# A change to a kernel

A Trainium2 kernel in raw Bass. Each change is traced through the code before it is run; then its result is given, and at the end why.

## The inputs

The reference program's inputs, by name, type and shape:

~~~text
x: float32 [6250, 64]
src: int32 [200000]
dst: int32 [200000]
edge_attr_16: float32 [200000, 16]
edge_attr_32: float32 [200000, 32]
L0_gnn_msg_w1: float32 [3, 144, 64]
L0_gnn_msg_b1: float32 [3, 64]
L0_gnn_msg_w2: float32 [3, 64, 64]
L0_gnn_msg_b2: float32 [3, 64]
L0_gnn_upd_w: float32 [3, 128, 64]
L0_gnn_upd_b: float32 [3, 64]
L1_gnn_W_f: float32 [160, 64]
L1_gnn_b_f: float32 [64]
L1_gnn_W_s: float32 [160, 64]
L1_gnn_b_s: float32 [64]
L1_gnn_gamma: float32 [64]
L1_gnn_beta: float32 [64]
L3_gnn_u: float32 [256, 64]
L3_gnn_W1: float32 [96, 128]
L3_gnn_b1: float32 [128]
L3_gnn_W2: float32 [192, 64]
L3_gnn_b2: float32 [64]
~~~

## The kernel

This version passes the check below. Parts that the changes do not touch are left out, as marked.

~~~python
from contextlib import ExitStack, contextmanager
import concourse.bass as bass
from concourse import mybir
F32 = mybir.dt.float32
I32 = mybir.dt.int32
BF16 = mybir.dt.bfloat16
FP16 = mybir.dt.float16
FP8 = mybir.dt.float8e4
ALU = mybir.AluOpType
ACT = mybir.ActivationFunctionType
AX = mybir.AxisListType.X
P = 128
# ... lines 13 to 24 left out
RUNS = (E + (GT - 1) * NW * NW) // GT
NG = -(-(RUNS + NW * (P - 1)) // P)
NG += -NG % 8
NS = NG * GE
NRUN = NG * P
# ... lines 30 to 42 left out
RUN_DST, RUN_THERE = GT * E32, GT * E32 + GT
# ... lines 44 to 46 left out
assert NW % WC == 0 and NG <= 4 * P
# ... lines 48 to 50 left out
def build(nc, x, src, dst, ea16, ea32, w1, b1, w2, b2, wu, bu, wf, bf, ws, bs, gamma, beta, v1_in, c1, v2, c2, out):
    ctx = ExitStack()
    def sb(name, shape, dt=F32):
        return ctx.enter_context(nc.sbuf_tensor(name, shape, dt))
    stage_sems = [[]]
    def sem(name):
        stage_sems[-1].append(nc.alloc_semaphore(name))
        return stage_sems[-1][-1]
# ... lines 59 to 66 left out
    with ctx:
# ... lines 68 to 70 left out
        src_hots = dram("src_hots", [NG * P, GE // 2], BF16)
        src_e32_t = dram("src_e32_t", [NG * P, P])
        src_hots_t = dram("src_hots_t", [NG * P, GE // 2], BF16)
        src_e_t = dram("src_e_t", [P * NG // 2, P])
        dst_hots = dram("dst_hots", [NG * P, GE], BF16)
        dst_hots_t = dram("dst_hots_t", [NG * P, GE // 2], BF16)
        dst_wide = dram("dst_wide", [NG // 2 * P, GE])
        spread_f = dram("spread_f", [NRUN, GT * D])
        base_row = [dram(f"base_row{k}", [1, 4 * P]) for k in range(2)]
        window_row = [dram(f"window_row{k}", [1, 4 * P], I32) for k in range(2)]
        X = sb("X", [P, NW, D])
        iota_f = sb("iota_f", [P, P])
        iota_b = sb("iota_b", [P, P], BF16)
        ident = sb("ident", [P, P])
        ident_b = sb("ident_b", [P, P], BF16)
        upper = sb("upper", [P, P])
        ones = sb("ones", [P, P])
        bins = sb("bins", [P, NW])
        valid = sb("valid", [P, 1])
# ... lines 90 to 96 stand in the diff
        wupd = sb("wupd", [P, 2, LAYERS, D])
        we = sb("we", [E16, LAYERS, D])
        wm2 = sb("wm2", [D, LAYERS, D])
        we_diag = sb("we_diag", [P, LAYERS, 8 * D])
        wm2_diag = sb("wm2_diag", [P, LAYERS, 2 * D])
        biases = sb("biases", [P, 3 * LAYERS, D])
        gate_bias = sb("gate_bias", [P, 2, D])
        gb = sb("gb", [P, 2, D])
        wgate = sb("wgate", [P, 4 * D])
# ... lines 106 to 121 left out
        small_i = sb("small_i", [P, NW], I32)
        banks = [ctx.enter_context(nc.psum_tensor(f"bank{i}", [P, 512], F32)) for i in range(7)]
        bank_bf = ctx.enter_context(nc.psum_tensor("bank_bf", [P, 1024], BF16))
        turn = sem("turn")
        ids_in = sem("ids_in")
# ... lines 127 to 133 left out
        def rolling(eng, steps, width, last_lag, tick):
            lead = -(-(width + last_lag) // width)
            whole = steps // width
            def at(i, k):
                def part(lag):
                    s = i * width + (k - lag)
                    if isinstance(i, int) and not 0 <= s < steps:
                        return None
                    return (k - lag) % width, s, i * width + (k - lag + 1), i + ((k - lag) // width + 1)
# ... lines 143 to 145 left out
            with eng.Fori(lead, whole) as i:
                for k in range(width):
                    tick(at(i, k))
            for t in range(whole * width, steps + last_lag):
                tick(at(t // width, t % width))
        def at_least(eng, s, value, scale=1):
            if isinstance(value, int) and value <= 0:
                return
            eng.wait_ge(s, value * scale)
# ... lines 155 to 164 left out
        b2left = kept.enter_context(nc.sbuf_tensor("b2left", [1, 2, LAYERS, 8 * D], F32))
# ... lines 166 to 170 left out
        keys_i = [ob(f"keys_i{o}", [P, C], I32) for o in range(2)]
        windows = ob("windows", [P, C], I32)
        win_rep = ob("win_rep", [P, C, 2, 4], BF16)
        both_f = ob("both_f", [P, C, 2])
        both_i = ob("both_i", [P, C, 2], I32)
        hots = [ob(f"hots{k}", [P, 2 * OC, WB], BF16) for k in range(4)]
        counts = ob("counts", [WB, 2, NW])
        counts_i = ob("counts_i", [NW, 2, NW], I32)
# ... lines 179 to 181 left out
        chunks_i = ob("chunks_i", [NW, 2], I32)
# ... lines 183 to 189 left out
        before = ob("before", [P, 4, NW])
        win4 = ob("win4", [P, 2, 4])
        base4 = ob("base4", [P, 2, 4])
        win4_i = ob("win4_i", [P, 2, 4], I32)
# ... lines 194 to 196 left out
        def window_hots(dve, to, first):
            cols = iota_b[:, 0:WB].rearrange("p (a q r) -> p a q r", a=1, r=4).broadcast_to([P, 2 * OC, WB // 4, 4])
            keys = win_rep[:, bass.ds(first, OC), :, :].rearrange("p c o (a r) -> p (c o) a r", a=1)
# ... lines 200 to 220 left out
        with ExitStack() as stack:
            ids_i = stack.enter_context(nc.sbuf_tensor("ids_i", [P, P], I32))
            block = stack.enter_context(nc.Block())
            @block.gpsimd
            def _(pool):
                pool.iota(ids_i[:], pattern=[[1, P]], base=0, channel_multiplier=0).then_inc(iota_ready, 1)
                pool.iota(group_ids[:].bitcast(I32), pattern=[[1, 4]], base=0, channel_multiplier=4).then_inc(iota_ready, 1)
# ... lines 228 to 311 left out
            def _(dve):
# ... lines 313 to 320 left out
                then(dve, dve.tensor_copy(small[:, 0, 0:4], group_ids[:].bitcast(I32)))
# ... lines 322 to 411 left out
        def centre_weights(dve):
# ... lines 413 to 431 left out
            for q in range(3):
# ... lines 433 to 437 left out
                rest = b2left[:, q, :, :].rearrange("p l (a f) -> p l a f", a=8)
                then(dve, dve.tensor_tensor(rest, left, piece, ALU.subtract))
                left = rest
# ... lines 441 to 455 left out
        def sort_edges():
# ... lines 457 to 460 left out
            slots = [sorting(f"slots{h}", [P, OC], I32) for h in range(WS)]
# ... lines 462 to 467 left out
            there_i = sorting("there_i", [P, OC], I32)
# ... lines 469 to 486 left out
            with nc.Block() as block:
                @block.sync
                def _(sp):
                    def load(h, i):
                        at_least(sp, copied[h], 3 * i)
                        cols = bass.ds((WS * i + h) * OC, OC)
# ... lines 493 to 517 left out
                def _(act):
                    def fill_dst(chunk):
                        act.dma_start(by_dst[0:P * FILL_RUNS * NFILL, :].rearrange("(p r) f -> p r f", p=P)[
                            :, bass.ds(chunk * FILL_RUNS, FILL_RUNS), :], fill_runs[:]).then_inc(filled_dst, 16)
# ... lines 522 to 728 left out
        def move_runs():
# ... lines 730 to 751 left out
            s = {n: sem(f"move_{n}") for n in ("ids", "past", "here", "noted", "targets", "aimed", "next", "own", "key",
# ... lines 753 to 760 left out
            with nc.Block() as block:
                @block.sync
                def _(sp):
                    def tick(part):
                        if p := part(0):
# ... lines 766 to 772 left out
                            sp.dma_start(rec[h][:], runs_in[:, bass.ds(MG * st, MG), :]).then_inc(rec_in[h], 16)
# ... lines 774 to 844 left out
                def _(pool):
                    for h in range(W):
                        pool.memset(run[h][:, :, RUN_DST:], 0.0).then_inc(s["blank"], 1)
                    pool.iota(ids_i[:], pattern=[[P, MG]], base=NRUN, channel_multiplier=1).then_inc(s["ids"], 1)
                    pool.iota(own_i[:], pattern=[[1, MG]], base=0, channel_multiplier=NG).then_inc(s["ids"], 1)
# ... lines 850 to 865 left out
                def _(dve):
                    dve.wait_ge(s["ids"], 2)
# ... lines 868 to 870 left out
                    def tick(part):
                        if p := part(0):
# ... lines 873 to 880 left out
                            dve.tensor_copy(here[:], rec[h][:, :, HERE].bitcast(I32)).then_inc(s["here"], 1)
                            at_least(dve, moved[h], 16 * MG * (nth - 1))
                            dve.tensor_copy(run[h][:, :, RUN_THERE].bitcast(I32), own[k][:]).then_inc(s["noted"], 1)
# ... lines 884 to 929 left out
        UG = 4
        WU = 4
# ... lines 932 to 945 left out
        def spread_edges(l):
# ... lines 947 to 954 left out
            with ExitStack() as stack:
# ... lines 956 to 967 left out
                def _(sp):
                    def tick(part):
                        if p := part(0):
                            h, st, n, nth = p
                            at_least(sp, s["expanded"], 4 * (n - WU))
                            sp.dma_start(hot_of[h][:].bitcast(BF16).rearrange("p (g j) n -> p g (j n)", g=UG),
                                         hots[:, bass.ds(UG * st, UG), :]).then_inc(hot_in[h], 16)
                            sp.dma_start(e_of[h][:], e_rows[:, bass.ds(UG // 2 * st, UG // 2), :]).then_inc(hot_in[h], 16)
# ... lines 976 to 1002 left out
                def _(pool):
                    def tick(part):
                        if p := part(0):
                            h, st, n, nth = p
                            w = window_ids(mybir.EngineType.Pool, 1, UG * st, UG)
                            at_least(pool, s["expanded"], 4 * (n - WU))
                            for g in range(UG):
                                pool.tensor_copy(near_of[h][:, g, :, :], NEAR_FAR[:, bass.ds(w[g], 1), 1, :, :]
                                                 .rearrange("p a q f -> p (a q) f")).then_inc(s["near"], 1)
                    rolling(pool, steps, WU, 0, tick)
                @block.scalar
                def _(act):
                    def tick(part):
                        if p := part(1):
                            h, st, n, nth = p
                            at_least(act, written[h], 16 * (nth - 1))
                            for r in (0, 1):
                                act.wait_ge(s["expanded"], 4 * (n - 1) + r + 1)
                                act.activation(pair_rows(h, r), quad(h, r), ACT.Copy).then_inc(s["act_out"], 1)
                        if p := part(2):
                            h, st, n, nth = p
                            act.wait_ge(s["act_out"], 2 * n)
                            act.wait_ge(s["dve_out"], 2 * n)
                            act.dma_start(rows[:, bass.ds(UG * st, UG), :],
                                          rows_of[h][:].rearrange("p k (g f) -> p (k g) f", g=2)).then_inc(written[h], 16)
# ... lines 1028 to 1032 left out
                    def tick(part):
                        if p := part(1):
                            h, st, n, nth = p
                            at_least(dve, written[h], 16 * (nth - 1))
                            for r in (2, 3):
                                dve.wait_ge(s["expanded"], 4 * (n - 1) + r + 1)
                                dve.tensor_copy(pair_rows(h, r), quad(h, r)).then_inc(s["dve_out"], 1)
                    rolling(dve, steps, WU, 1, tick)
        def mpnn_pass(l):
            steps = NG // 2
# ... lines 1043 to 1048 left out
            gather_ids = lb("gather_ids", [P, 2 * WA], I32, 2)
# ... lines 1050 to 1055 left out
            SPLIT = GT
            rest = lb("rest", [P, SPLIT, D], F32, 2)
# ... lines 1058 to 1061 left out
            s = {n: sem(f"{n}_l{l}") for n in (
                "key", "hot", "turned", "hot_t", "near", "z", "square1", "sum1", "relu", "relu_turned", "relu_t", "v_ps",
                "square2", "sum2", "root", "rec", "message", "rest", "piece2", "hot_wide", "acc_ps", "acc_first", "acc_added", "ids", "sized", "at")}
# ... lines 1065 to 1080 left out
            def wide_row(st):
                return wides[:, bass.ds(st, 1), :]
# ... lines 1083 to 1095 left out
            with nc.Block() as block:
                @block.sync
                def _(sp):
                    def tick(part):
                        if first and (p := part(0)) and p[0] % 2 == 0:
                            h, st, n, nth = p
                            at_least(sp, s["key"], n + 1 - WB8)
                            sp.dma_start(rec[h // 2][:], slot_rows[0][:, bass.ds(2 * st, 4), :]).then_inc(rec_in[h // 2], 16)
                        if first and (p := part(4)) and p[0] % 2 == 1:
                            h, st, n, nth = p
                            sp.wait_ge(s["hot"], n)
                            sp.dma_start(hots[:, bass.ds(2 * (st - 1), 4), :],
                                         state[:, (h - 1) * TILE:(h + 1) * TILE].bitcast(BF16).rearrange("p (g s) -> p g s", g=4)
                                         ).then_inc(kept[h // 2], 16)
                        if first and (p := part(4)):
                            h, st, n, nth = p
                            sp.wait_ge(s["hot_t"], n)
                            sp.dma_start(hots_t[:, bass.ds(2 * st, 2), :], packed(hot_t[h % WA])).then_inc(kept_t[h], 16)
                        if not first and (p := part(0)):
                            h, st, n, nth = p
                            at_least(sp, s["near"], n - WA)
                            sp.dma_start(packed(hot_t[h % WA]), hots_t[:, bass.ds(2 * st, 2), :]).then_inc(hot_t_in[h % WA], 16)
                        if p := part(0):
# ... lines 1119 to 1121 left out
                            for g in range(2):
                                sp.dma_start(near_of[h % WA][:, g, :], NEAR_FAR[:, bass.ds(w[g], 1), 0, :, :]
                                             .rearrange("p a q f -> p (a q f)")).then_inc(near_of_in[h % WA], 16)
                        if first and (p := part(7)) and p[0] % 2 == 1:
                            h, st, n, nth = p
                            sp.wait_ge(s["hot_wide"], n)
                            sp.dma_start(wides[:, bass.ds(st - 1, 2), :],
                                         wide_pair[h % WA // 2][:].rearrange("p a j n -> p a (j n)")).then_inc(kept_wide[h % WA // 2], 16)
                        if not first and (p := part(4)):
                            h, st, n, nth = p
                            at_least(sp, s["acc_ps"], n - WB8)
                            sp.dma_start(hot[h][:, 0:GT, :].rearrange("p (a j) n -> p a (j n)", a=1),
                                         hots[:, bass.ds(2 * st, 1), :]).then_inc(hot_in[h], 16)
                        if not first and (p := part(7)):
                            h, st, n, nth = p
                            at_least(sp, s["acc_ps"], n - WA)
# ... lines 1138 to 1147 left out
                def _(pool):
                    def take_ids(k, first_step):
                        pool.tensor_copy(gather_ids[k][:], run_ids[:, bass.ds(2 * first_step, 2 * WA)]).then_inc(s["ids"], 1)
# ... lines 1151 to 1156 left out
                    def tick(part):
                        if p := part(0):
                            h, st, n, nth = p
                            if h % WA == 0:
                                pool.wait_ge(s["ids"], 2 * nth - (h < WA))
# ... lines 1162 to 1164 left out
                        if first and (p := part(6)):
                            h, st, n, nth = p
                            pool.wait_ge(s["hot"], n)
                            at_least(pool, s["acc_ps"], n - WA)
# ... lines 1169 to 1171 left out
                        if p := part(8):
                            h, st, n, nth = p
                            pool.wait_ge(s["message"], n)
                            at_least(pool, s["acc_ps"], n - 2)
                            pool.tensor_tensor(rest[h % 2][:], m[h % WA][:, 0:SPLIT, :], top(m[h % WA])[:, 0:SPLIT, :],
                                               ALU.subtract).then_inc(s["rest"], 1)
                        if p := part(0):
                            h, st, n, nth = p
                            if h % WA == WA - 1 and not (isinstance(st, int) and st + 1 >= steps):
                                take_ids(1 - h // WA, st + 1)
                            pool.sem_inc(turn, 1)
                            gather(h, 1)
                        if p := part(8):
                            h, st, n, nth = p
                            pool.wait_ge(s["rest"], n)
                            pool.tensor_tensor(piece2[h % 2][:], rest[h % 2][:], top(rest[h % 2]),
                                               ALU.subtract).then_inc(s["piece2"], 1)
                    if first:
                        pool.wait_ge(ids_in, 16)
                    take_ids(0, 0)
                    rolling(pool, steps, WB8, 8, tick)
                @block.vector
                def _(dve):
# ... lines 1195 to 1197 left out
                    def tick(part):
# ... lines 1199 to 1208 left out
                        if first and (p := part(2)):
                            h, st, n, nth = p
                            dve.wait_ge(s["key"], n)
                            at_least(dve, s["acc_ps"], n - WB8)
# ... lines 1213 to 1224 left out
                        if p := part(10):
                            h, st, n, nth = p
                            w = window_ids(mybir.EngineType.DVE, 0, 2 * st, 2)
                            dve.wait_ge(s["acc_ps"], n)
                            for g in range(2):
                                row = ACC[:, bass.ds(w[g], 1), :].rearrange("p a f -> p (a f)")
# ... lines 1231 to 1237 left out
                        if p := part(8):
                            h, st, n, nth = p
                            dve.wait_ge(s["rec"], n + WA)
                            at_least(dve, s["acc_ps"], n - WA)
# ... lines 1242 to 1246 left out
                def _(act):
                    act.preload_act_table_set("sqrt_and_friends")
                    def tick(part):
# ... lines 1250 to 1273 left out
                        if p := norms(part):
                            h, k, n = p
                            act.wait_ge(s["sized"], WA)
                            act.wait_ge(s["sum1"], min(k, steps) if isinstance(k, int) else k)
# ... lines 1278 to 1287 left out
                def _(pe):
                    def segment_sums(part):
                        if p := part(10):
# ... lines 1291 to 1299 left out
                            rows = (top(m[h % WA]), top(rest[h % 2]), piece2[h % 2][:])
# ... lines 1301 to 1307 left out
                            last.then_inc(s["acc_ps"], 1)
# ... lines 1309 to 1351 left out
                            last.then_inc(s["v_ps"], 1)
                        if first and (p := part(2)):
                            h, st, n, nth = p
                            pe.wait_ge(s["hot"], n)
                            at_least(pe, s["hot_t"], n - 1)
                            for t in range(2 * GT):
                                last = pe.transpose(BO[:, t * P:(t + 1) * P], hot[h][:, t, :], ident_b[:])
                            last.then_inc(s["turned"], 1)
                    rolling(pe, steps, WB8, 10, tick)
# ... lines 1361 to 1367 stand in the diff
            update, normed, gate = l > 0, l in (0, LAYERS), l == LAYERS
            width = 2 * D
            LU, LA, LN = 1, 2, 3 if update else 0
            LT = LN + 1 if normed else LA + 1
            LB = LT + 1
            last_lag = LB + 2
            weight = wgate if gate else wtab
            near_w, far_w = (wgate[:, 0:width], wgate[:, width:]) if gate else (wtab[:, l, :], None)
            bias = gate_bias[:].rearrange("p k f -> p (k f)") if gate else table_bias[:, l, :, :].rearrange("p k f -> p (k f)")
            with ExitStack() as stack:
# ... lines 1378 to 1393 left out
                h_ps, acc_ps, up_ps = banks[0][:], banks[1][:], banks[2:4]
# ... lines 1395 to 1421 left out
                def _(pe):
# ... lines 1423 to 1437 left out
                    def tick(part):
# ... lines 1439 to 1457 left out
                        if update and (i := part(0)) is not None:
# ... lines 1459 to 1461 left out
                            turn(acc_ps, ACC, i).then_inc(s["acc_turned"], 1)
# ... lines 1463 to 1470 left out
                def _(act):
                    def tick(part):
                        if update and (i := part(LU)) is not None:
                            at, nw = windows_of(i)
                            cols, deep = (nw + 1) // 2, min(nw, 2) * D
                            for side, ps, turned, done in ((h_t, h_ps, "h_turned", "h_t"), (acc_t, acc_ps, "acc_turned", "acc_t")):
# ... lines 1477 to 1524 left out
                def _(dve):
# ... lines 1526 to 1587 left out
                    if gate:
# ... lines 1589 to 1591 left out
                        then(dve, dve.scalar_tensor_tensor(out=own_runs[:], in0=own_part[:], scalar=float(NG), in1=own_runs[:],
# ... lines 1593 to 1632 left out
        def arrived(eng, dma_sems, h, nth, parts=1):
            eng.wait_ge(dma_sems[h], nth * 16 * parts)
        def spread_gate():
            steps = NG // UG
# ... lines 1637 to 1642 left out
            with ExitStack() as stack:
# ... lines 1644 to 1656 left out
                def _(sp):
                    def tick(part):
                        if p := part(0):
                            h, st, n, nth = p
                            at_least(sp, s["expanded"], UG * (n - WU))
                            sp.dma_start(hot_of[h][:].bitcast(BF16).rearrange("p (g j) n -> p g (j n)", g=UG),
                                         hots_t[:, bass.ds(UG * st, UG), :]).then_inc(hot_in[h], 16)
                    rolling(sp, steps, WU, 0, tick)
                @block.tensor
                def _(pe):
                    def tick(part):
                        if p := part(1):
                            h, st, n, nth = p
                            arrived(pe, hot_in, h, nth)
                            for g in range(UG):
                                pe.wait_ge(s["near"], UG * (n - 1) + g + 1)
                                at_least(pe, s["dve_out" if g % 2 else "act_out"], 2 * (n - 3) + g // 2 + 1)
                                pe.sem_inc(s["at"], 1)
                                for j in range(GT):
                                    for q in range(3):
                                        last = pe.matmul(quads[UG * (h % 2) + g][:, 2 * D * j:2 * D * (j + 1)],
                                                         lhsT=hot_of[h][:, g * GT + j, :],
                                                         rhs=near_of[h % 2][:, g, q, :],
                                                         start=q == 0, stop=q == 2)
                                last.then_inc(s["expanded"], 1)
                    rolling(pe, steps, WU, 1, tick)
                @block.gpsimd
                def _(pool):
                    def tick(part):
                        if p := part(0):
                            h, st, n, nth = p
                            w = window_ids(mybir.EngineType.Pool, 0, UG * st, UG)
                            at_least(pool, s["expanded"], UG * (n - 2))
                            for g in range(UG):
                                pool.tensor_copy(near_of[h % 2][:, g, :, :], GATEB[:, bass.ds(w[g], 1), :, :]
                                                 .rearrange("p a q f -> p (a q) f")).then_inc(s["near"], 1)
                    rolling(pool, steps, WU, 0, tick)
                @block.scalar
                def _(act):
                    def tick(part):
                        if p := part(1):
                            h, st, n, nth = p
                            at_least(act, written[h], 16 * (nth - 1))
                            for g in range(0, UG, 2):
                                act.wait_ge(s["expanded"], UG * (n - 1) + g + 1)
                                act.activation(rows_of[h][:, g, :], quads[UG * (h % 2) + g], ACT.Copy).then_inc(s["act_out"], 1)
                        if p := part(2):
                            h, st, n, nth = p
                            act.wait_ge(s["act_out"], 2 * n)
                            act.wait_ge(s["dve_out"], 2 * n)
                            act.dma_start(rows[:, bass.ds(UG * st, UG), :], rows_of[h][:]).then_inc(written[h], 16)
# ... lines 1708 to 1712 left out
                    def tick(part):
                        if p := part(1):
                            h, st, n, nth = p
                            at_least(dve, written[h], 16 * (nth - 1))
                            for g in range(1, UG, 2):
                                dve.wait_ge(s["expanded"], UG * (n - 1) + g + 1)
                                dve.tensor_copy(rows_of[h][:, g, :], quads[UG * (h % 2) + g]).then_inc(s["dve_out"], 1)
                    rolling(dve, steps, WU, 1, tick)
        def gate_pass():
            steps = NG // 2
            s = {n: sem(f"gate_{n}") for n in (
                "ids", "near", "z_low", "z", "sig", "size", "exp", "log", "soft", "m", "rest", "piece2", "piece2_v",
                "hot_wide", "acc_ps", "acc_first", "acc_added", "at")}
# ... lines 1726 to 1734 left out
            NARROW, LOW = 6, 3
            with ExitStack() as stack:
# ... lines 1737 to 1746 left out
                ids = tiles("ids", [P, 2 * WA], I32)
# ... lines 1748 to 1754 left out
                rest = tiles("rest", [P, NARROW, D])
# ... lines 1756 to 1766 left out
                def _(sp):
                    def tick(part):
                        if p := part(0):
                            h, st, n, nth = p
                            at_least(sp, s["near"], 2 * (n - WA))
                            sp.dma_start(by_group(hot_t[h % WA]), hots_t[:, bass.ds(2 * st, 2), :]).then_inc(near_in[h % WA], 16)
                            sp.dma_start(e_t[h % WA][:], e_rows[:, bass.ds(2 * st, 2), :]).then_inc(near_in[h % WA], 16)
                            w = window_ids(mybir.EngineType.SP, 1, 2 * st, 2)
                            for g in range(2):
                                sp.dma_start(near_of[h % WA][:, g, :, :].rearrange("p q f -> p (q f)"),
                                             NEARB[:, bass.ds(w[g], 1), :, :].rearrange("p a q f -> p (a q f)")
                                             ).then_inc(near_of_in[h % WA], 16)
                        if p := part(4):
                            h, st, n, nth = p
                            at_least(sp, s["acc_ps"], n - WB8)
                            sp.dma_start(by_group(hot[h]), hots[:, bass.ds(2 * st, 2), :]).then_inc(hot_in[h], 16)
                    rolling(sp, steps, WB8, 4, tick)
                @block.gpsimd
                def _(pool):
                    def take_ids(k, first_step):
                        pool.tensor_copy(ids[k][:], own_runs[:, bass.ds(2 * first_step, 2 * WA)]).then_inc(s["ids"], 1)
                    def gather(h, g):
                        pool.indirect_dma_start(
                            out=z[h][:, g, :], out_offset=None, in_=spread_g,
                            in_offset=bass.IndirectOffsetOnAxis(
                                ap=ids[h // WA][:, 2 * (h % WA) + g:2 * (h % WA) + g + 1], axis=0),
                        ).then_inc(far_ready[h], 16)
                    def tick(part):
                        if p := part(0):
                            h, st, n, nth = p
                            if h % WA == 0:
                                pool.wait_ge(s["ids"], ring(h, nth))
# ... lines 1799 to 1801 left out
                        if p := part(8):
                            h, st, n, nth = p
                            pool.wait_ge(s["m"], n)
                            at_least(pool, s["acc_ps"], n - 2)
                            pool.tensor_tensor(rest[h % 2][:], m[h % WA][:, 0:NARROW, :], top(m[h % WA])[:, 0:NARROW, :],
                                               ALU.subtract).then_inc(s["rest"], 1)
                        if p := part(0):
                            h, st, n, nth = p
                            if h % WA == WA - 1 and not (isinstance(st, int) and st + 1 >= steps):
                                at_least(pool, s["z"], n - WA)
                                take_ids(1 - h // WA, st + 1)
                            pool.sem_inc(turn, 1)
                            gather(h, 1)
                        if p := part(8):
                            h, st, n, nth = p
                            pool.wait_ge(s["rest"], n)
                            pool.tensor_tensor(piece2[h % 2][:, LOW:, :], rest[h % 2][:, LOW:, :], top(rest[h % 2])[:, LOW:, :],
                                               ALU.subtract).then_inc(s["piece2"], 1)
                    take_ids(0, 0)
                    rolling(pool, steps, WB8, 8, tick)
                @block.tensor
                def _(pe):
                    def tick(part):
                        if p := part(9):
# ... lines 1826 to 1832 left out
                            rows = (top(m[h % WA]), top(rest[h % 2]), piece2[h % 2][:])
# ... lines 1834 to 1841 left out
                            last.then_inc(s["acc_ps"], 1)
# ... lines 1843 to 1867 left out
                def _(dve):
                    then(dve, dve.memset(ACC[:], 0.0))
                    def add_row(n, h, w, g):
                        row = ACC[:, bass.ds(w[g], 1), :].rearrange("p a f -> p (a f)")
# ... lines 1872 to 1878 left out
                    def tick(part):
# ... lines 1880 to 1887 left out
                        if add:
                            dve.wait_ge(s["acc_ps"], add[2])
# ... lines 1890 to 1899 left out
                        if p := part(7):
# ... lines 1901 to 1903 left out
                            at_least(dve, s["acc_ps"], n - WA)
# ... lines 1905 to 1907 left out
                        if p := part(8):
                            h, st, n, nth = p
                            dve.wait_ge(s["rest"], n)
                            at_least(dve, s["acc_ps"], n - 2)
                            dve.tensor_tensor(piece2[h % 2][:, 0:LOW, :], rest[h % 2][:, 0:LOW, :], top(rest[h % 2])[:, 0:LOW, :],
# ... lines 1913 to 1915 left out
                def _(act):
# ... lines 1917 to 1922 left out
                    def tick(part):
# ... lines 1924 to 1936 left out
                        if p := part(7):
                            h, st, n, nth = p
                            act.wait_ge(hot_in[h], 16 * nth)
                            at_least(act, s["acc_ps"], n - WA)
# ... lines 1941 to 1951 left out
        def load_own_runs(sp):
            sp.dma_start(own_runs[:], slot_rows[1][:, :, HERE].bitcast(I32), allow_slow_non_contiguous=True).then_inc(own_in, 16)
# ... lines 1954 to 1963 left out
        def settle(name, batch):
            s = {n: sem(f"{name}_{n}") for n in (
                "node_sums", "node_means", "mean_ps", "acc_centre", "valid", "acc_square", "part", "var_ps", "bn_root", "bn_rec",
                "scale", "with_h", "with_beta", "scaled", "x_next", "zeroed", "x_sum", "x_mean", "centre", "square", "size", "root",
                "rec", "h", "top", "rest", "middle", "last")}
# ... lines 1969 to 1979 left out
            with nc.Block() as block:
# ... lines 1981 to 1990 left out
                def _(dve):
# ... lines 1992 to 2011 left out
                    def tick(part):
# ... lines 2013 to 2045 left out
                        if (i := part(1)) is not None:
                            dve.wait_ge(s["size"], i + 1)
                            dve.wait_ge(s["top"], i + 1)
                            dve.tensor_tensor(S[:, rows_of(i), :], H[:, rows_of(i), :], NEAR_FAR[:, rows_of(i), 0, 0, :],
                                              ALU.subtract).then_inc(s["rest"], 1)
                    ticks(tick)
                @block.scalar
                def _(act):
# ... lines 2054 to 2061 left out
                    def tick(part):
# ... lines 2063 to 2066 left out
                        if (i := part(2)) is not None:
                            act.wait_ge(s["rest"], i + 1)
# ... lines 2069 to 2098 left out
        def spread_pass(name):
            steps = NG // UG
# ... lines 2101 to 2107 left out
            with ExitStack() as stack:
# ... lines 2109 to 2115 left out
                def _(sp):
                    def tick(part):
                        if p := part(0):
                            h, st, n, nth = p
                            at_least(sp, s["expanded"], 2 * (n - WU))
                            sp.dma_start(hot_of[h][:].bitcast(BF16).rearrange("p (g j) n -> p g (j n)", g=UG),
                                         hots[:, bass.ds(UG * st, UG), :]).then_inc(hot_in[h], 16)
                    rolling(sp, steps, WU, 0, tick)
                @block.tensor
                def _(pe):
                    def tick(part):
                        if p := part(1):
                            h, st, n, nth = p
                            arrived(pe, hot_in, h, nth)
                            pe.wait_ge(s["near"], UG * n)
                            for k in range(2):
                                at_least(pe, s["dve_out" if k else "act_out"], n - WU)
                                pe.sem_inc(s["at"], 1)
                                for i in range(HALF):
                                    t = HALF * k + i
                                    for q in range(3):
                                        last = pe.matmul(halves[2 * h + k][:, D * i:D * (i + 1)], lhsT=hot_of[h][:, t, :],
                                                         rhs=near_of[h][:, t // GT, q, :], start=q == 0, stop=q == 2)
                                last.then_inc(s["expanded"], 1)
                    rolling(pe, steps, WU, 1, tick)
                @block.gpsimd
                def _(pool):
                    def tick(part):
                        if p := part(0):
                            h, st, n, nth = p
                            w = window_ids(mybir.EngineType.Pool, 1, UG * st, UG)
                            at_least(pool, s["expanded"], 2 * (n - WU))
                            for g in range(UG):
                                pool.tensor_copy(near_of[h][:, g, :, :], NEAR_FAR[:, bass.ds(w[g], 1), 0, :, :]
                                                 .rearrange("p a q f -> p (a q) f")).then_inc(s["near"], 1)
                    rolling(pool, steps, WU, 0, tick)
                @block.scalar
                def _(act):
                    def tick(part):
                        if p := part(1):
                            h, st, n, nth = p
                            at_least(act, written[h], 16 * (nth - 1))
                            act.wait_ge(s["expanded"], 2 * n - 1)
                            act.activation(rows_of[h][:, 0, :], halves[2 * h], ACT.Copy).then_inc(s["act_out"], 1)
                        if p := part(2):
                            h, st, n, nth = p
                            act.wait_ge(s["act_out"], n)
                            act.wait_ge(s["dve_out"], n)
                            act.dma_start(rows[:, bass.ds(UG * st, UG), :],
                                          rows_of[h][:].rearrange("p k (g f) -> p (k g) f", g=UG // 2)).then_inc(written[h], 16)
                    rolling(act, steps, WU, 2, tick)
                    for h in range(WU):
                        act.wait_ge(written[h], 16 * len(range(h, steps, WU)))
                @block.vector
                def _(dve):
                    def tick(part):
                        if p := part(1):
                            h, st, n, nth = p
                            at_least(dve, written[h], 16 * (nth - 1))
                            dve.wait_ge(s["expanded"], 2 * n)
                            dve.tensor_copy(rows_of[h][:, 1, :], halves[2 * h + 1]).then_inc(s["dve_out"], 1)
                    rolling(dve, steps, WU, 1, tick)
        def sum_pass(name, with_edges):
            steps = NG // UG
            s = {n: sem(f"{name}_{n}") for n in ("ids", "acc_ps", "whole", "rest", "second", "last", "ones_e", "rest_e", "last_e")}
            acc_added = [sem(f"{name}_acc_added{g}") for g in range(UG)]
            hot_in = [sem(f"{name}_dst_hot_in{h}") for h in range(WU)]
            rec_in = [sem(f"{name}_rec_in{h}") for h in range(WU)]
            rows_ready = [sem(f"{name}_rows_ready{h}") for h in range(WU)]
            hots = dst_hots.rearrange("(p g) s -> p g s", p=P)
            SW = D + E32 + 1 if with_edges else D
            with ExitStack() as stack:
                def tiles(tile, shape, dt=F32, slots=WU):
                    return [stack.enter_context(nc.sbuf_tensor(f"{name}_{tile}{h}", shape, dt)) for h in range(slots)]
                hot_of = tiles("dst_hot", [P, UG * GT, P], BF16)
                RT = UG * GT * D
                rows_in = [state[:, h * RT:(h + 1) * RT].rearrange("p (t f) -> p t f", f=D) for h in range(WU)]
                HT = UG * GT // 2
                whole = [x_.rearrange("p (t f) -> p t f", f=D) for x_ in (banks[4][:], banks[5][:])]
                rest = [x_.rearrange("p (t f) -> p t f", f=D) for x_ in (banks[6][:], bank_bf[:].bitcast(F32))]
# ... lines 2196 to 2198 left out
                ids = tiles("ids", [P, 2 * UG], I32, 2)
                if with_edges:
                    rec = tiles("rec", [P, UG, RUN_W])
                    rest_e = tiles("rest_e", [P, UG * GT, E32], F32, 2)
                    last_e = tiles("last_e", [P, UG * GT, E32 + 1], BF16, 2)
# ... lines 2204 to 2206 left out
                @block.sync
                def _(sp):
                    def load(h, i):
                        st = i * WU + h
                        at_least(sp, s["acc_ps"], st - WU + 1)
                        sp.dma_start(hot_of[h][:].rearrange("p (g j) n -> p g (j n)", g=UG),
                                     hots[:, bass.ds(UG * st, UG), :]).then_inc(hot_in[h], 16)
                        if with_edges:
                            sp.dma_start(rec[h][:],
                                         slot_rows[0][:, bass.ds(UG * st, UG), :]).then_inc(rec_in[h], 16)
# ... lines 2217 to 2233 stand in the diff
                            pool.indirect_dma_start(
# ... lines 2235 to 2241 stand in the diff
                    if with_edges:
# ... lines 2243 to 2249 stand in the diff
                            at_least(dve, s["acc_ps"], n - 2)
                            dve.tensor_tensor(rest_e[h % 2][:].rearrange("p (g j) f -> p g (j f)", g=UG),
                                              rec[h][:, :, 0:GT * E32], rec[h][:].bitcast(BF16)[:, :, 1:2 * GT * E32:2],
                                              ALU.subtract).then_inc(s["rest_e"], 1)
                            dve.wait_ge(s["rest_e"], n)
                            dve.tensor_tensor(last_e[h % 2][:, :, 0:E32], rest_e[h % 2][:],
                                              rest_e[h % 2][:].bitcast(BF16)[:, :, 1:2 * E32:2],
                                              ALU.subtract).then_inc(s["last_e"], 1)
                        if p := part(0):
                            h, st, n, nth = p
                            arrived(dve, rows_ready, h, nth, UG)
                            for k in range(2):
                                dve.wait_ge(s["whole"], 2 * (n - 1) + k + 1)
                                at_least(dve, s["last"], 2 * (n - 2) + k + 1)
                                dve.tensor_tensor(rest[k], whole[k], top(rows_in[h])[:, k * HT:(k + 1) * HT, :],
                                                  ALU.subtract).then_inc(s["rest"], 1)
                        if p := part(2):
                            h, st, n, nth = p
                            w = window_ids(mybir.EngineType.DVE, 0, UG * st, UG)
                            dve.wait_ge(s["acc_ps"], n)
                            for g in range(UG):
                                row = (SUMS if with_edges else ACC)[:, bass.ds(w[g], 1), :].rearrange("p a f -> p (a f)")
                                dve.tensor_tensor(row, row, banks[h][:, g * P:g * P + SW], ALU.add).then_inc(acc_added[g], 1)
                                dve.wait_ge(acc_added[g], n)
                        if p := part(0):
                            h, st, n, nth = p
                            at_least(dve, s["acc_ps"], n - 2)
                            for k in range(2):
                                dve.wait_ge(s["second"], 2 * (n - 1) + k + 1)
                                dve.tensor_tensor(last_of[h % 2][:, k * HT:(k + 1) * HT, :], rest[k],
# ... lines 2280 to 2282 left out
                def _(act):
                    def tick(part):
                        if p := part(0):
                            h, st, n, nth = p
                            arrived(act, rows_ready, h, nth, UG)
                            for k in range(2):
                                at_least(act, s["rest"], 2 * (n - 2) + k + 1)
                                act.activation(whole[k], rows_in[h][:, k * HT:(k + 1) * HT, :],
                                               ACT.Copy).then_inc(s["whole"], 1)
                            at_least(act, s["acc_ps"], n - 2)
                            for k in range(2):
                                act.wait_ge(s["rest"], 2 * (n - 1) + k + 1)
                                act.activation(middle[h % 2][:, k * HT:(k + 1) * HT, :], rest[k],
                                               ACT.Copy).then_inc(s["second"], 1)
                    rolling(act, steps, WU, 0, tick)
                @block.tensor
                def _(pe):
                    def tick(part):
                        if p := part(1):
                            h, st, n, nth = p
                            hot, bank = hot_of[h], banks[h]
                            arrived(pe, hot_in, h, nth)
                            at_least(pe, acc_added[UG - 1], n - WU)
                            if with_edges:
                                arrived(pe, rec_in, h, nth)
                                pe.wait_ge(s["last_e"], n)
                                first = rec[h][:].bitcast(BF16)
                                second = rest_e[h % 2][:].bitcast(BF16)
                                for g in range(UG):
                                    for j in range(GT):
                                        t, at = g * GT + j, g * P + D
                                        pe.matmul(bank[:, at:at + E32 + 1], lhsT=hot[:, t, :], rhs=last_e[h % 2][:, t, :],
                                                  start=(j == 0), stop=False, skip_group_check=True)
                                        pe.matmul(bank[:, at:at + E32], lhsT=hot[:, t, :], rhs=second[:, t, 1:2 * E32:2],
# ... lines 2317 to 2320 left out
                            arrived(pe, rows_ready, h, nth, UG)
                            pe.wait_ge(s["second"], 2 * n)
# ... lines 2323 to 2331 left out
                            last.then_inc(s["acc_ps"], 1)
# ... lines 2333 to 2344 left out
        with ExitStack() as stack:
# ... lines 2346 to 2410 left out
                def tick(part):
                    if (i := part(0)) is not None:
                        at, nw = windows_of(i)
                        cols, deep = (nw + 1) // 2, min(nw, 2) * D
                        act.wait_ge(s["h_turned"], i + 1)
                        at_least(act, s["product"], i - 1)
                        act.activation(h_t[i % 2][0:deep, 0:cols, :].rearrange("p k n -> p (k n)"), h_ps[0:deep, 0:cols * P],
                                       ACT.Copy).then_inc(s["h_t"], 1)
                        act.wait_ge(s["low_turned"], i + 1)
                        low = min(nw, 4)
                        act.activation(sums_t[i % 2][:, 0:low, :].rearrange("p k n -> p (k n)"), low_ps[0:SW, 0:low * P],
                                       ACT.Copy).then_inc(s["low_t"], 1)
# ... lines 2423 to 2425 left out
                def tick(part):
                    if (i := part(0)) is not None:
                        at, nw = windows_of(i)
                        if nw > 4:
                            dve.wait_ge(s["high_turned"], i + 1)
                            at_least(dve, s["product"], i - 1)
                            dve.tensor_copy(sums_t[i % 2][:, 4:nw, :].rearrange("p k n -> p (k n)"),
                                            high_ps[0:SW, 0:(nw - 4) * P]).then_inc(s["high_t"], 1)
                    if (i := part(1)) is not None:
                        at, nw = windows_of(i)
                        dve.wait_ge(s["product"], i + 1)
                        dve.wait_ge(s["biased"], i + 1)
                        for e, n in sides(nw):
                            dve.tensor_tensor(S[:, at.start + e:at.stop:2, :], X[:, at.start + e:at.stop:2, :],
                                              product_ps[i % 2][e][:, 0:n * D].rearrange("p (k f) -> p k f", f=D),
                                              ALU.add).then_inc(s["summed"], 1)
# ... lines 2442 to 2449 left out
            def _(sp):
                n_out = 0
                for i in range(len(CHUNKS)):
                    at, nw = windows_of(i)
                    sp.wait_ge(s["summed"], sum(len(sides(windows_of(k)[1])) for k in range(i + 1)))
                    whole = min(at.stop, NW - 1)
                    if whole > at.start:
                        sp.dma_start(out[at.start * P:whole * P, :].rearrange("(w p) f -> p w f", p=P),
                                     S[:, at.start:whole, :]).then_inc(table_out, 16)
# ... lines 2459 to 2479 left out
~~~

## The check

Each version is built for the chip and then run in the instruction-level simulator with its race detector on. The run must end, and the outputs must be finite and agree with the reference within bounds. A version can fail by a data race, a semaphore race, a deadlock, NaN or inf, wrong values, a read of memory that it has not written, or a refusal by the build. The simulator fills memory that was never written with NaN and refuses most reads of bytes that still belong to an earlier tile.

## Change 1, to the kernel above

~~~diff
--- before.py
+++ after.py
@@ -90,7 +90,7 @@
         group_ids = sb("group_ids", [P, 4])
         window_of = sb("window_of", [1, 2, 4 * P], I32)
         window_base = sb("window_base", [P, 2, 4 * P])
-        run_ids = sb("run_ids", [P, NG], I32)
+        run_ids = sb("run_ids", [P, NG + 8], I32)
         own_runs = sb("own_runs", [P, NG], I32)
         own_part = sb("own_part", [P, NG], I32)
         wtab = sb("wtab", [P, LAYERS, 2 * D])
@@ -1361,7 +1361,7 @@
             layer.close()
         def load_run_ids(sp):
             runs_of = slot_rows[0]
-            sp.dma_start(run_ids[:], runs_of[:, :, RUN_THERE].bitcast(I32), allow_slow_non_contiguous=True).then_inc(ids_in, 16)
+            sp.dma_start(run_ids[:, :NG], runs_of[:, :, RUN_THERE].bitcast(I32), allow_slow_non_contiguous=True).then_inc(ids_in, 16)
         WIN = 8
         CHUNKS = [(a, min(a + WIN, NW)) for a in range(0, NW, WIN)]
         def node_sweep(l, far=None, loads=None):
@@ -2217,17 +2217,11 @@
                     by_slot(sp, steps, WU, load)
                 @block.gpsimd
                 def _(pool):
-                    def take_ids(k, first_step):
-                        pool.tensor_copy(ids[k][:], run_ids[:, bass.ds(UG * first_step, 2 * UG)]).then_inc(s["ids"], 1)
                     def gather(h, i):
                         st = i * WU + h
                         at_least(pool, s["acc_ps"], st - WU + 1)
                         if h % 2 == 0:
                             pool.wait_ge(s["ids"], 2 * i + h // 2 + 1)
-                        elif not (isinstance(st, int) and st + 1 >= steps):
-                            for k in range(2):
-                                at_least(pool, rows_ready[(h + 1 + k) % WU], (i + h // 2) * 16 * UG)
-                            take_ids(1 - h // 2, st + 1)
                         pool.sem_inc(turn, 1)
                         for g in range(UG):
                             col = h % 2 * UG + g
@@ -2235,7 +2229,6 @@
                                 out=rows_in[h][:, g * GT:(g + 1) * GT, :].rearrange("p j f -> p (j f)"), out_offset=None,
                                 in_=spread_f, in_offset=bass.IndirectOffsetOnAxis(ap=ids[h // 2][:, col:col + 1], axis=0),
                             ).then_inc(rows_ready[h], 16)
-                    take_ids(0, 0)
                     by_slot(pool, steps, WU, gather)
                 @block.vector
                 def _(dve):
@@ -2243,7 +2236,17 @@
                         for k in range(2):
                             dve.memset(last_e[k][:, :, E32:], 1.0).then_inc(s["ones_e"], 1)
                         dve.wait_ge(s["ones_e"], 2)
-                    def tick(part):
+                    def take_ids(k, first_step):
+                        dve.tensor_copy(ids[k][:], run_ids[:, bass.ds(UG * first_step, 2 * UG)]).then_inc(s["ids"], 1)
+                    for k in range(2):
+                        take_ids(k, 2 * k)
+                    def tick(part):
+                        if (p := part(0)) and p[0] % 2 == 1:
+                            h, st, n, nth = p
+                            if not (isinstance(st, int) and st + 3 >= steps):
+                                for k in (h - 1, h):
+                                    arrived(dve, rows_ready, k, nth, UG)
+                                take_ids(h // 2, st + 3)
                         if with_edges and (p := part(0)):
                             h, st, n, nth = p
                             arrived(dve, rec_in, h, nth)
~~~

### Trace

1. The hunks, in order.
 - `run_ids` grows from `[P, NG]` to `[P, NG + 8]` I32, 32 more bytes per partition.
 - `load_run_ids` now writes `run_ids[:, :NG]`; `ids_in` still gets 16.
 - In `sum_pass`, the Pool `take_ids`, its call in `gather`, its `rows_ready` waits and the opening `take_ids(0, 0)` go. The `s["ids"]` wait at even `h` stays.
 - On DVE, `take_ids` appears. A prologue fills `ids[0]` and `ids[1]`, and at odd `h` the tick waits on `rows_ready[h-1]` and `rows_ready[h]` and refills `ids[h//2]` from `st + 3`.

2. Operands. The new copy is `dve.tensor_copy(ids[k][:], run_ids[:, bass.ds(UG * first_step, 2 * UG)])`. With `UG = 4` it is `[P, 8]` I32 to `[P, 8]` I32, both in SBUF, which is legal on DVE. The Trainium skill's VectorE page says integers pass through fp32 and stay exact only below 2^24. The assert `NG <= 4 * P` gives `NRUN = NG * P <= 65536`, so run numbers of that order are exact. The DMA keeps matching `[P, NG]` shapes on both sides.

3. Does each gather get the right ids?
 - Prologue: `take_ids(0, 0)` copies columns 0 to 7 (steps 0, 1). `take_ids(1, 2)` copies columns 8 to 15 (steps 2, 3).
 - Tick `st=1`, `h=1`: set 0 gets first_step 4, columns 16 to 23 (steps 4, 5).
 - Tick `st=3`, `h=3`: set 1 gets first_step 6 (steps 6, 7).
 - `gather` uses `ids[h // 2]` at column `h % 2 * UG + g`. Step 4 (`h=0`) reads set 0 columns 0 to 3, and step 7 (`h=3`) reads set 1 columns 4 to 7. These agree.

4. Counts of `s["ids"]`. The wait is `2 * i + h // 2 + 1`: 1 at step 0, 2 at step 2, 3 at step 4, 4 at step 6. The increments are 2 in the prologue, the third at tick 1 and the fourth at tick 3. In trip `i`, tick `h=1` makes count `2i+3`, which is what step `4(i+1)` waits for. Odd steps follow an even step's wait on Pool. All increments come from one engine, and the skill gives VectorE's queue as strict FIFO, so a count names one copy. No semaphore race here.

5. Can DVE overwrite ids that a gather still reads? Tick `st=5` (`h=1`, `nth=2`) rewrites set 0, used by steps 4 and 5. It first runs `arrived(dve, rows_ready, k, nth, UG)` for `k` in (0, 1), waiting for `2 * 16 * 4 = 128` on each. That counts every one of the four gathers in both rounds, and the skill says only the full increment means the data has landed. The index reads are over by then.

6. Can the next round's increments meet the wait on `rows_ready[h-1]`? PE may finish step 4 before DVE's tick 5, so `acc_ps` could release step 8 in slot 0 early. Step 8, however, waits `s["ids"] >= 5`, and the fifth increment is the copy in tick 5 itself, after that wait. Slot 1's next gather, step 9, needs `acc_ps >= 6`, hence PE step 5, which needs DVE's later work in tick 5. Both are ordered behind the waits.

7. Deadlock? At tick 5 DVE waits for the step 5 gather, which needs `acc_ps >= 5 - 4 + 1 = 2`. PE steps 0 and 1 need `last_e`, `second`, `rows_ready` and the last pieces, all from DVE ticks 0 and 1 or other engines. Their bank wait `n - WU` is not positive. Generally the step `st` gather needs PE through step `st-4` and ids filled at tick `st-3` or earlier. DVE already has `arrived(dve, rows_ready, h, nth, UG)` later in the same tick, so only the position moves, ahead of `last_e`. `last_e` of step `st` is not needed for the step `st` gather. No cycle.

8. Who orders the `run_ids` load before DVE's read? The printed wait is `pool.wait_ge(ids_in, 16)` in `mpnn_pass`. The `sum_pass` Pool code had no wait of its own, so its ordering had to come from an earlier block. DVE starts in the same `sum_pass` block. The code that calls the passes is left out; no printed line shows a load overlapping this block.

9. Last trips. The guard `not (isinstance(st, int) and st + 3 >= steps)` does nothing while `st` is a loop value. `rolling` runs `Fori(lead, whole)`, `whole = steps // 4`. In its last trip `h=3`, `st = 4*whole - 1`, so columns start at `16*whole + 8`. Is that inside `NG + 8`?
 - `NG` is a multiple of 8. `mpnn_pass` has the same guard form with `rolling(pool, steps, WB8, 8, tick)`; its last looped `take_ids` at `h=7` reads from column `16 * (NG // 16)` for 8 columns of the old `[P, NG]`.
 - That stays inside only when `NG % 16 == 8`, provided the loop has trips.
 - With `NG = 16*whole + 8`, the new read is columns `NG` to `NG + 7`, exactly the pad. It is in bounds.

10. Who writes the pad? The printed writer is `run_ids[:, :NG]` only, and no hunk adds a fill. So the last looped trip copies eight unwritten int32 columns into `ids[1]`. Is this used? Those ids are for steps `steps` and `steps + 1`. The tail has steps `4*whole` (`h=0`) and `4*whole + 1` (`h=1`), both on set 0, filled at `h=1` of the last trip from columns `16*whole` to `NG - 1`. Set 1 is never gathered from again, and the extra `s["ids"]` increment meets no wait. The fill is a float NaN pattern; read as I32 it is an ordinary integer, so no NaN value arises in this copy and nothing reaches an output. Whether the simulator objects to an integer read of such bytes is not shown by the printed code.

11. Tail guard. At tick `4*whole + 1`, `st + 3 = steps + 2 >= steps`, so there is no copy. Nothing lies past the pad.

12. Weighing. Ids, counts, overwrites and waits close, and bounds close exactly at the pad. The riskiest new access is the last looped `take_ids` into columns `NG` to `NG + 7`: unwritten, integer, never consumed. What closes it for values is that `ids[h // 2]` in the tail selects only set 0. A pass is somewhat more likely than not. The runner-up is G, should an unwritten integer copy be refused in itself; a race or a deadlock is much less likely.

Verdict before the run: it passes the check (chance of passing: 57 in 100).

### Result

The version read memory that it had not written, or went out of bounds.

~~~text
RuntimeError: Attempt to read data for sbuf tensor run_ids (id: 18) accessed memory that's uninitialized
~~~

## Trying a fix

Step 10 of the trace found this: the message's "uninitialized" SBUF tensor `run_ids` (id 18) is the pad `NG` to `NG + 7`, read by the last looped `take_ids`. The repair must write those columns before DVE copies them, since a loop-valued `st` escapes the guard.

~~~diff
--- before.py
+++ after.py
@@ -2239,4 +2239,5 @@
                     def take_ids(k, first_step):
                         dve.tensor_copy(ids[k][:], run_ids[:, bass.ds(UG * first_step, 2 * UG)]).then_inc(s["ids"], 1)
+                    then(dve, dve.memset(run_ids[:, NG:].bitcast(F32), 0.0))
                     for k in range(2):
                         take_ids(k, 2 * k)
~~~

The memset fills exactly the eight pad columns with zero bits, disjoint from the DMA's `[:, :NG]`, and `then` likely waits for its completion before DVE reads on. Ids and the counts of `s["ids"]` stay as they were, and set 1 is not gathered from after that copy. The risks are that `then` is left out of the print, and a fault hidden behind the first message. A pass is likely. Chance of passing: 85 in 100.

The patched version passed the check.

The run confirms that writing the pad before the copy cures the read; that `then` waits rests on left-out lines. It ran in the simulator, not on a chip. "The repair must write those columns" is too strong: leaving out the last looped copy would do too. The price is one memset and likely one wait ahead of the prologue in each `sum_pass`; no part of the change is given up. The memset changes no id that a gather uses; it only makes the pad written before the unused copy reads it.

## Why change 1 failed

The check's own list names the case: "a read of memory that it has not written" is among the ways a version can fail, and here neither the integer dtype nor the unused result excused the copy.

Before the change the refill ran one step ahead, from `st + 1`. At `st = 4*whole - 1` it took columns `16*whole` to `16*whole + 7`. With `NG = 16*whole + 8`, inferred in step 9, these are the last eight columns that the DMA writes. On a chip (not run) the code points to no harm: the tail's two steps gather through `ids[0]`.

The trace in hindsight. Step 10 found the unwritten columns, then let the copy through because its ids are never used and the fill "read as I32 it is an ordinary integer". It left open whether the simulator objects, as "not shown by the printed code". The section on the check points the other way: it lists a read of memory that the version has not written among the failures and names no exception for dtype or for an unused result, and the run refused this copy. Step 12 carried the gap into the forecast and kept G as the runner-up only.

The address arithmetic of step 9 holds. Steps 4 to 7 recount correctly, and the patched version, which leaves those counts and waits alone, passed.

To carry over. When a buffer is padded so that a loop's last prefetch stays in bounds, check which instruction writes the pad before that prefetch, or leave that prefetch out, because the simulator refuses the read even when the copied integers are never used.
